# A change to a kernel

A Trainium2 kernel in Tile for eight cores. Each change is traced through the code before it is run; then its result is given, and at the end why.

## The inputs

From the reference program:

~~~python
kernel_name = 'mk_xattn_seq_d1_seqx_r4_473709'
_drawn_inputs = setup_float32
def setup_float32(seed: int=0):
    np.random.seed(seed)
    _w = jnp.asarray
    def _rec_inputs():
        import jax
        import jax.numpy as jnp
        _rk = jax.random.key(0)
        x = -0.000125 + 0.9999 * jax.random.normal(jax.random.fold_in(_rk, 1), (2, 512, 512), jnp.float32)
        _lenS = 512 - jax.random.randint(jax.random.fold_in(_rk, 7), (2,), 0, max(1, 512 // 4) + 1, jnp.int32)
        _lenS2 = 1024 - jax.random.randint(jax.random.fold_in(_rk, 8), (2,), 0, max(1, 1024 // 4) + 1, jnp.int32)
        _ctx_1024P = jax.random.normal(jax.random.fold_in(_rk, 11), (2, 16, 256), jnp.float32)
        _ctx_1024c = jax.random.dirichlet(jax.random.fold_in(_rk, 511), 0.3 * jnp.ones((16,), jnp.float32), (2, 1024))
        _ctx_1024t = jnp.einsum('bsk,bkd->bsd', _ctx_1024c, _ctx_1024P)
        _ctx_1024t = _ctx_1024t * jax.lax.rsqrt(jnp.mean(jnp.square(_ctx_1024t)) + 1e-12) * 0.953939
        ctx_1024 = 4.13588e-05 + 0.999923 * (_ctx_1024t + 0.3 * jax.random.normal(jax.random.fold_in(_rk, 611), (2, 1024, 256), jnp.float32))
        return (x, ctx_1024)
    x, ctx_1024 = _rec_inputs()
    def _L0_xattn_setup():
        import jax, jax.numpy as jnp
        import numpy as np
        EPS = 1e-06
        def _rmsnorm(x, w):
            var = jnp.mean(jnp.square(x), axis=-1, keepdims=True)
            return x * jax.lax.rsqrt(var + EPS) * w
        key = jax.random.key(0)
        ks = jax.random.split(key, 6)
        B, N, M = (4, 1024, 512)
        d_model, memory_dim = (512, 256)
        hidden_states = jax.random.normal(ks[0], (B, N, d_model), dtype=jnp.float32)
        memory = jax.random.normal(ks[1], (B, M, memory_dim), dtype=jnp.float32)
        W_mem = jax.random.normal(ks[2], (d_model, memory_dim), dtype=jnp.float32) / np.sqrt(memory_dim)
        W_gate = jax.random.normal(ks[3], (d_model, 2 * d_model), dtype=jnp.float32) / np.sqrt(2 * d_model)
        b_gate = jax.random.normal(ks[4], (d_model,), dtype=jnp.float32) * 0.01
        norm_w = jnp.ones((d_model,), dtype=jnp.float32)
        return {'hidden_states': hidden_states, 'memory': memory, 'W_mem': W_mem, 'W_gate': W_gate, 'b_gate': b_gate, 'norm_w': norm_w}
    _L0_xattn_all = _L0_xattn_setup()
    _L0_xattn_in = {k: v for k, v in _L0_xattn_all.items() if k in ('W_mem', 'W_gate', 'b_gate', 'norm_w')}
    del _L0_xattn_all
    return {'x': x, 'ctx_1024': ctx_1024, 'L0_xattn_W_mem': _L0_xattn_in['W_mem'], 'L0_xattn_W_gate': _L0_xattn_in['W_gate'], 'L0_xattn_b_gate': _L0_xattn_in['b_gate'], 'L0_xattn_norm_w': _L0_xattn_in['norm_w']}
def setup_float32(seed=0):
    import zlib
    import numpy as np
    out = dict(_drawn_inputs(seed))
    spreads = {'L0_xattn_norm_w': (1.0, 0.2)}
    factors = {'L0_xattn_b_gate': 53.777}
    for name, (base, spread) in spreads.items():
        noise = np.random.default_rng([zlib.crc32(name.encode()), seed]).standard_normal(out[name].shape)
        drawn = base * np.exp(spread * noise) if base else spread * noise
        out[name] = jnp.asarray(drawn.astype(out[name].dtype))
    for name, factor in factors.items():
        out[name] = (out[name] * factor).astype(out[name].dtype)
    return out
def setup_inputs():
    return {k: jnp.asarray(v).astype(jnp.bfloat16) for k, v in setup_float32(0).items()}
~~~

## The kernel

This version passes the check below.

~~~python
import concourse.bass as bass
import concourse.tile as tile
from concourse import mybir
from concourse.libnrt import (
    PhysicalAddress,
    get_dma_mask_from_physical,
    logical_to_physical_core_id,
)
BF = mybir.dt.bfloat16
F32 = mybir.dt.float32
ACTF = mybir.ActivationFunctionType
ALU = mybir.AluOpType
P = 128
D = 512
E = 256
M = 1024
EPS = 1e-6
def input_shard_spec():
    return {
        "x": ("core_a", ("core_b", "hbm"), None),
        "ctx_1024": ("core_a", None, None),
    }
def kernel(tc, ins, outs):
    nc = tc.nc
    x_d = ins["x"][0]
    ctx_d = ins["ctx_1024"][0]
    wm_d = ins["L0_xattn_W_mem"]
    wg_d = ins["L0_xattn_W_gate"]
    b_d = ins["L0_xattn_b_gate"]
    nw_d = ins["L0_xattn_norm_w"]
    out_d = outs[0]
    with (
        tc.tile_pool(name="sb", bufs=1) as sb,
        tc.tile_pool(name="ps", bufs=1, space=bass.MemoryType.PSUM) as ps,
    ):
        x = sb.tile([P, D], BF, name="x")
        ctx = sb.tile([P, 8, E], BF, name="ctx")
        wm = sb.tile([P, 4, E], BF, name="wm")
        wg = sb.tile([P, 4, 2 * D], BF, name="wg")
        bias = sb.tile([1, D], BF, name="bias")
        nw = sb.tile([P, D], BF, name="nw")
        nc.sync.dma_start(out=x[:], in_=x_d[:, :])
        nc.scalar.dma_start(out=wm[:], in_=wm_d[:, :].rearrange("(c p) e -> p c e", p=P))
        ctx_r = ctx_d[:, :].rearrange("(p c) e -> p c e", c=8)
        nc.sync.dma_start(out=ctx[:, 0:4, :], in_=ctx_r[:, 0:4, :])
        nc.scalar.dma_start(out=ctx[:, 4:8, :], in_=ctx_r[:, 4:8, :])
        wg_r = wg_d[:, :].rearrange("(c p) f -> p c f", p=P)
        nc.sync.dma_start(out=wg[:, :, D : 2 * D], in_=wg_r[:, :, D : 2 * D])
        nc.scalar.dma_start(out=wg[:, :, 0:D], in_=wg_r[:, :, 0:D])
        nc.sync.dma_start(out=bias[:], in_=b_d[:].unsqueeze(0))
        nc.sync.dma_start(out=nw[:], in_=nw_d[:].unsqueeze(0).to_broadcast([P, D]))
        ident = sb.tile([P, P], BF, name="ident")
        ones = sb.tile([P, P], BF, name="ones")
        mhalf = sb.tile([P, 1], F32, name="mhalf")
        nc.vector.memset(ones[:], 1.0)
        nc.gpsimd.affine_select(
            out=ident[:], in_=ones[:], compare_op=ALU.is_equal, fill=0.0, base=0,
            pattern=[[-1, P]], channel_multiplier=1,
        )
        nc.vector.memset(mhalf[:], -0.5)
        nc.scalar.preload_act_table(ACTF.Exp)
        xT = sb.tile([P, 4, P], BF, name="xT")
        xwT = sb.tile([P, 2, P], BF, name="xwT")
        ctxT = sb.tile([P, 2, M], BF, name="ctxT")
        wmT = sb.tile([P, 2, D], BF, name="wmT")
        wgT = sb.tile([P, 8, D], BF, name="wgT")
        mT = sb.tile([P, 2, D], BF, name="mT")
        t = ps.tile([P, 4, P], BF, name="t0", tag="tr", bufs=2)
        for c in range(4):
            nc.tensor.transpose(t[:, c, :], x[:, c * P : (c + 1) * P], ident[:])
        nc.vector.tensor_copy(xT[:], t[:])
        xw = ps.tile([P, 2, P], F32, name="xw", tag="misc", bufs=1)
        for eb in range(2):
            for dc in range(4):
                nc.tensor.matmul(
                    xw[:, eb, :], wm[:, dc, eb * P : (eb + 1) * P], xT[:, dc, :],
                    start=dc == 0, stop=dc == 3,
                )
        nc.vector.tensor_copy(xwT[:], xw[:])
        sc = ps.tile([P, 2, 512], F32, name="sc", tag="s", bufs=1)
        st = ps.tile([P, 8, P], F32, name="st", tag="st", bufs=1)
        mx2 = sb.tile([P, 2], F32, name="mx2")
        for h in range(2):
            t = ps.tile([P, 2, 4, P], BF, name="t1", tag="tr", bufs=2)
            for eb in range(2):
                for c in range(4):
                    nc.tensor.transpose(
                        t[:, eb, c, :], ctx[:, h * 4 + c, eb * P : (eb + 1) * P], ident[:]
                    )
            nc.vector.tensor_copy(ctxT[:, :, h * 512 : (h + 1) * 512], t[:].rearrange("p b c n -> p b (c n)"))
            for eb in range(2):
                nc.tensor.matmul(
                    sc[:, h, :], xwT[:, eb, :], ctxT[:, eb, h * 512 : (h + 1) * 512],
                    start=eb == 0, stop=eb == 1,
                )
            nc.vector.reduce_max(mx2[:, h : h + 1], sc[:, h, :], axis=mybir.AxisListType.X)
        negmx = sb.tile([P, 1], F32, name="negmx")
        nc.vector.tensor_reduce(negmx[:], mx2[:], axis=mybir.AxisListType.X, op=ALU.max, negate=True)
        diag = sb.tile([P, P], BF, name="diag")
        nc.vector.tensor_scalar_mul(diag[:], ident[:], negmx[:])
        expT = sb.tile([P, 8, P], BF, name="expT")
        for h in range(2):
            for c in range(4 * h, 4 * h + 4):
                for eb in range(2):
                    nc.tensor.matmul(
                        st[:, c, :], ctxT[:, eb, c * P : (c + 1) * P], xwT[:, eb, :],
                        start=eb == 0, stop=False,
                    )
                nc.tensor.matmul(st[:, c, :], ones[:], diag[:], start=False, stop=True)
            nc.scalar.activation(
                expT[:, 4 * h : 4 * h + 4, :], st[:, 4 * h : 4 * h + 4, :], ACTF.Exp,
                scale=1.0 / (D ** 0.5),
            )
        t = ps.tile([P, 2, 4, P], BF, name="t2", tag="tr", bufs=2)
        for eb in range(2):
            for c in range(4):
                nc.tensor.transpose(t[:, eb, c, :], wm[:, c, eb * P : (eb + 1) * P], ident[:])
        nc.vector.tensor_scalar_mul(wmT[:], t[:].rearrange("p b c n -> p b (c n)"), 0.5)
        for f in (4, 6, 0, 2):
            t = ps.tile([P, 2, 4, P], BF, name="t3", tag="tr", bufs=2)
            for j in range(2):
                for c in range(4):
                    nc.tensor.transpose(
                        t[:, j, c, :], wg[:, c, (f + j) * P : (f + j + 1) * P], ident[:]
                    )
            nc.scalar.copy(wgT[:, f : f + 2, :], t[:].rearrange("p b c n -> p b (c n)"))
        for eb in range(2):
            mp = ps.tile([P, D], F32, name="mp", tag="misc", bufs=1)
            for dc in range(4):
                nc.tensor.matmul(
                    mp[:], wm[:, dc, eb * P : (eb + 1) * P], wgT[:, 4 + dc, :],
                    start=dc == 0, stop=dc == 3,
                )
            nc.vector.tensor_copy(mT[:, eb, :], mp[:])
        cs = ps.tile([P, 3, P], F32, name="cs", tag="misc", bufs=1)
        for c in range(8):
            nc.tensor.matmul(cs[:, 2, :], ones[:], expT[:, c, :], start=c == 0, stop=c == 7)
        for eb in range(2):
            for c in range(8):
                nc.tensor.matmul(
                    cs[:, eb, :], ctx[:, c, eb * P : (eb + 1) * P], expT[:, c, :],
                    start=c == 0, stop=c == 7,
                )
        rs = sb.tile([P, P], F32, name="rs")
        nc.vector.reciprocal(rs[:], cs[:, 2, :])
        cT = sb.tile([P, 2, P], BF, name="cT")
        for eb in range(2):
            nc.vector.tensor_mul(cT[:, eb, :], cs[:, eb, :], rs[:])
        g = ps.tile([P, D], F32, name="g", tag="g", bufs=1)
        biasmm = nc.tensor.matmul(g[:], ones[0:1, :], bias[:], start=True, stop=False)
        for f in range(4):
            nc.tensor.matmul(g[:], xT[:, f, :], wgT[:, f, :], start=False, stop=False)
        for eb in range(2):
            nc.tensor.matmul(g[:], cT[:, eb, :], mT[:, eb, :], start=False, stop=eb == 1)
        mc = ps.tile([P, D], F32, name="mc", tag="s", bufs=1)
        for eb in range(2):
            nc.tensor.matmul(mc[:], cT[:, eb, :], wmT[:, eb, :], start=eb == 0, stop=eb == 1)
        th = sb.tile([P, D], F32, name="th")
        nc.scalar.activation(th[:], g[:], ACTF.Tanh, scale=0.5)
        t1 = sb.tile([P, D], BF, name="t1s")
        nc.vector.scalar_tensor_tensor(t1[:], th[:], 1.0, mc[:], op0=ALU.add, op1=ALU.mult)
        f = sb.tile([P, D], BF, name="f")
        nc.vector.tensor_add(f[:], t1[:], x[:])
        sq = sb.tile([P, D], BF, name="sq")
        ss = sb.tile([P, 1], F32, name="ss")
        nc.scalar.activation(sq[:], f[:], ACTF.Square, accum_out=ss[:])
        v = sb.tile([P, 1], F32, name="v")
        nc.vector.tensor_scalar(v[:], ss[:], 1.0 / D, EPS, op0=ALU.mult, op1=ALU.add)
        rstd = sb.tile([P, 1], F32, name="rstd")
        nc.gpsimd.tensor_tensor(rstd[:], v[:], mhalf[:], op=ALU.pow)
        o = sb.tile([P, D], BF, name="o")
        nc.vector.scalar_tensor_tensor(o[:], f[:], rstd[:], nw[:], op0=ALU.mult, op1=ALU.mult)
        out_r = out_d[:, :, :].rearrange("b (r p) d -> p b r d", p=P)
        allo = sb.tile([P, 8, D], BF, name="allo")
        with tc.collective(replica_groups=[list(range(8))], shared_outs=[allo[:]], sems=1) as cc:
            (recv,) = cc.sems
            for arm in tc.SwitchCoreId([mybir.EngineType.Pool, mybir.EngineType.SP]):
                rank = arm.logical % 8
                root_l = arm.logical - rank
                node = arm.logical // 128
                base = node * 128
                ps_ = arm.pa.phys
                pd = logical_to_physical_core_id(root_l - base, arm.node_id_4, trn_type="TRN2")
                tgt = PhysicalAddress.from_phys(pd)
                mask = get_dma_mask_from_physical(ps_, pd)
                engines = [e for e in range(16) if mask >> e & 1][:8]
                m8 = sum(1 << e for e in engines)
                cc.remote_dma(
                    allo[:, rank, :], o[:], remote_sem=recv, pid=tgt.pnc,
                    routing_id=tgt.rid, dma_engine_mask=m8,
                )
                if rank == 0:
                    cc.wait_inc(recv, 64, acquire=[allo[:]])
                    nc.sync.dma_start(out=out_r, in_=allo[:].rearrange("p (b r) d -> p b r d", b=2))
~~~

## The check

Each version is built for the chip and then run in the instruction-level simulator with its race detector on. The run must end, and the outputs must be finite and agree with the reference within bounds. A version can fail by a data race, a semaphore race, a deadlock, NaN or inf, wrong values, a read of memory that it has not written, or a refusal by the build. The simulator fills memory that was never written with NaN and refuses most reads of bytes that still belong to an earlier tile. Tile gives a tile its slot at its first write; tiles of one tag take their slots in the order in which the code first writes them, while other ready work may be reordered; a deadlock over slots is found when the kernel is built.

## Change 1, to the kernel above

~~~diff
--- before.py
+++ after.py
@@ -1,6 +1,7 @@
 import concourse.bass as bass
 import concourse.tile as tile
 from concourse import mybir
+from concourse.kernels.custom_comms.operand import DstId, remote_transfer
 from concourse.libnrt import (
     PhysicalAddress,
     get_dma_mask_from_physical,
@@ -10,16 +11,28 @@
 F32 = mybir.dt.float32
 ACTF = mybir.ActivationFunctionType
 ALU = mybir.AluOpType
+AX = mybir.AxisListType.X
+ET = mybir.EngineType
 P = 128
 D = 512
 E = 256
 M = 1024
+S = 64
 EPS = 1e-6
+SCALE = 1.0 / (D ** 0.5)
 def input_shard_spec():
     return {
         "x": ("core_a", ("core_b", "hbm"), None),
         "ctx_1024": ("core_a", None, None),
+        "L0_xattn_W_gate": (("core_a", "core_b", "hbm"), None),
     }
+def phys_of(arm, rank):
+    base = arm.logical - arm.logical % 8 - 128 * (arm.logical // 128)
+    return logical_to_physical_core_id(base + rank, arm.node_id_4, trn_type="TRN2")
+def engines_of(mask):
+    return [e for e in range(16) if mask >> e & 1]
+def bits(engines):
+    return sum(1 << e for e in engines)
 def kernel(tc, ins, outs):
     nc = tc.nc
     x_d = ins["x"][0]
@@ -36,159 +49,219 @@
         x = sb.tile([P, D], BF, name="x")
         ctx = sb.tile([P, 8, E], BF, name="ctx")
         wm = sb.tile([P, 4, E], BF, name="wm")
-        wg = sb.tile([P, 4, 2 * D], BF, name="wg")
+        wms = sb.tile([S, E], BF, name="wms")
+        wg = sb.tile([S, 2 * D], BF, name="wg")
         bias = sb.tile([1, D], BF, name="bias")
         nw = sb.tile([P, D], BF, name="nw")
         nc.sync.dma_start(out=x[:], in_=x_d[:, :])
         nc.scalar.dma_start(out=wm[:], in_=wm_d[:, :].rearrange("(c p) e -> p c e", p=P))
         ctx_r = ctx_d[:, :].rearrange("(p c) e -> p c e", c=8)
-        nc.sync.dma_start(out=ctx[:, 0:4, :], in_=ctx_r[:, 0:4, :])
-        nc.scalar.dma_start(out=ctx[:, 4:8, :], in_=ctx_r[:, 4:8, :])
-        wg_r = wg_d[:, :].rearrange("(c p) f -> p c f", p=P)
-        nc.sync.dma_start(out=wg[:, :, D : 2 * D], in_=wg_r[:, :, D : 2 * D])
-        nc.scalar.dma_start(out=wg[:, :, 0:D], in_=wg_r[:, :, 0:D])
+        for q in range(4):
+            eng = nc.sync if q % 2 == 0 else nc.scalar
+            eng.dma_start(out=ctx[:, 2 * q : 2 * q + 2, :], in_=ctx_r[:, 2 * q : 2 * q + 2, :])
+        nc.sync.dma_start(out=wg[:], in_=wg_d[:, :])
+        pid = nc.sync.partition_id()
+        nc.sync.dma_start(out=wms[:], in_=wm_d[bass.ds(pid * S, S), :])
         nc.sync.dma_start(out=bias[:], in_=b_d[:].unsqueeze(0))
         nc.sync.dma_start(out=nw[:], in_=nw_d[:].unsqueeze(0).to_broadcast([P, D]))
         ident = sb.tile([P, P], BF, name="ident")
+        identf = sb.tile([P, P], F32, name="identf")
         ones = sb.tile([P, P], BF, name="ones")
-        mhalf = sb.tile([P, 1], F32, name="mhalf")
+        onesf = sb.tile([P, P], F32, name="onesf")
+        junk = sb.tile([P, D], BF, name="junk")
         nc.vector.memset(ones[:], 1.0)
+        nc.vector.memset(junk[:], 0.0)
+        nc.vector.memset(onesf[:], 1.0)
         nc.gpsimd.affine_select(
             out=ident[:], in_=ones[:], compare_op=ALU.is_equal, fill=0.0, base=0,
             pattern=[[-1, P]], channel_multiplier=1,
         )
-        nc.vector.memset(mhalf[:], -0.5)
+        nc.gpsimd.tensor_copy(identf[:], ident[:])
         nc.scalar.preload_act_table(ACTF.Exp)
         xT = sb.tile([P, 4, P], BF, name="xT")
         xwT = sb.tile([P, 2, P], BF, name="xwT")
         ctxT = sb.tile([P, 2, M], BF, name="ctxT")
-        wmT = sb.tile([P, 2, D], BF, name="wmT")
-        wgT = sb.tile([P, 8, D], BF, name="wgT")
-        mT = sb.tile([P, 2, D], BF, name="mT")
-        t = ps.tile([P, 4, P], BF, name="t0", tag="tr", bufs=2)
-        for c in range(4):
-            nc.tensor.transpose(t[:, c, :], x[:, c * P : (c + 1) * P], ident[:])
-        nc.vector.tensor_copy(xT[:], t[:])
-        xw = ps.tile([P, 2, P], F32, name="xw", tag="misc", bufs=1)
-        for eb in range(2):
-            for dc in range(4):
-                nc.tensor.matmul(
-                    xw[:, eb, :], wm[:, dc, eb * P : (eb + 1) * P], xT[:, dc, :],
-                    start=dc == 0, stop=dc == 3,
-                )
-        nc.vector.tensor_copy(xwT[:], xw[:])
-        sc = ps.tile([P, 2, 512], F32, name="sc", tag="s", bufs=1)
-        st = ps.tile([P, 8, P], F32, name="st", tag="st", bufs=1)
-        mx2 = sb.tile([P, 2], F32, name="mx2")
-        for h in range(2):
-            t = ps.tile([P, 2, 4, P], BF, name="t1", tag="tr", bufs=2)
-            for eb in range(2):
+        slab = sb.tile([P, 8, S], BF, name="slab")
+        g2s = sb.tile([P, 4, S], BF, name="g2s")
+        wall = sb.tile([P, 8, 8, S], BF, name="wall")
+        allo = sb.tile([P, 2, 8, E], BF, name="allo")
+        cc_cm = tc.collective(
+            replica_groups=[list(range(8))], shared_outs=[wall[:], allo[:]], sems=3
+        )
+        with cc_cm as cc:
+            sem_w, sem_a, sem_b = cc.sems
+            warm = ps.tile([P, D], F32, name="warm", tag="g", bufs=1)
+            for i in range(6):
+                nc.tensor.matmul(warm[:], junk[:, 0:P], junk[:], start=True, stop=True)
+            t = ps.tile([P, 4, P], BF, name="t0", tag="tr", bufs=2)
+            for c in range(4):
+                nc.tensor.transpose(t[:, c, :], x[:, c * P : (c + 1) * P], ident[:])
+            nc.vector.tensor_copy(xT[:], t[:])
+            xw = ps.tile([P, 2, P], F32, name="xw", tag="misc", bufs=1)
+            for eb in range(2):
+                for dc in range(4):
+                    nc.tensor.matmul(
+                        xw[:, eb, :], wm[:, dc, eb * P : (eb + 1) * P], xT[:, dc, :],
+                        start=dc == 0, stop=dc == 3,
+                    )
+            nc.vector.tensor_copy(xwT[:], xw[:])
+            sc = [
+                ps.tile([P, 2, E], F32, name="sc0", tag="sc0", bufs=1),
+                ps.tile([P, 2, E], F32, name="sc1", tag="sc1", bufs=1),
+            ]
+            mx = sb.tile([P, 4], F32, name="mx")
+            for q in range(4):
+                t = ps.tile([P, 2, 2, P], BF, name="t1", tag="tr", bufs=2)
+                for c in range(2):
+                    for eb in range(2):
+                        nc.tensor.transpose(
+                            t[:, eb, c, :], ctx[:, q * 2 + c, eb * P : (eb + 1) * P], ident[:]
+                        )
+                dst = ctxT[:, :, q * E : (q + 1) * E]
+                src = t[:].rearrange("p b c n -> p b (c n)")
+                if q % 2 == 0:
+                    nc.scalar.copy(dst, src)
+                else:
+                    nc.vector.tensor_copy(dst, src)
+                s = sc[q // 2][:, q % 2, :]
+                for eb in range(2):
+                    nc.tensor.matmul(
+                        s, xwT[:, eb, :], ctxT[:, eb, q * E : (q + 1) * E],
+                        start=eb == 0, stop=eb == 1,
+                    )
+                nc.vector.reduce_max(mx[:, q : q + 1], s, axis=AX)
+            negm = sb.tile([P, 1], F32, name="negm")
+            nc.vector.tensor_reduce(negm[:], mx[:], axis=AX, op=ALU.max, negate=True)
+            nms = sb.tile([P, 1], F32, name="nms")
+            nc.vector.tensor_scalar_mul(nms[:], negm[:], SCALE)
+            ex = sb.tile([P, M], BF, name="ex")
+            expT = sb.tile([P, 8, P], BF, name="expT")
+            s2 = sb.tile([P, 2], F32, name="s2")
+            for h in range(2):
+                nc.scalar.activation(
+                    ex[:, h * 512 : (h + 1) * 512], sc[h][:].rearrange("p a n -> p (a n)"),
+                    ACTF.Exp, bias=nms[:], scale=SCALE, accum_out=s2[:, h : h + 1],
+                )
+            for h in range(2):
+                t = ps.tile([P, 4, P], BF, name="t4", tag="tr", bufs=2)
                 for c in range(4):
                     nc.tensor.transpose(
-                        t[:, eb, c, :], ctx[:, h * 4 + c, eb * P : (eb + 1) * P], ident[:]
-                    )
-            nc.vector.tensor_copy(ctxT[:, :, h * 512 : (h + 1) * 512], t[:].rearrange("p b c n -> p b (c n)"))
-            for eb in range(2):
+                        t[:, c, :], ex[:, (4 * h + c) * P : (4 * h + c + 1) * P], ident[:]
+                    )
+                nc.vector.tensor_copy(expT[:, 4 * h : 4 * h + 4, :], t[:])
+            s1 = sb.tile([P, 1], F32, name="s1")
+            nc.vector.tensor_add(s1[:], s2[:, 0:1], s2[:, 1:2])
+            rs = sb.tile([P, 1], F32, name="rs")
+            nc.vector.reciprocal(rs[:], s1[:])
+            diag = sb.tile([P, P], F32, name="diag")
+            nc.vector.tensor_scalar_mul(diag[:], identf[:], rs[:])
+            rb = ps.tile([P, P], F32, name="rb", tag="misc", bufs=1)
+            nc.tensor.matmul(rb[:], onesf[:], diag[:], start=True, stop=True)
+            rbs = sb.tile([P, P], F32, name="rbs")
+            nc.scalar.copy(rbs[:], rb[:])
+            t = ps.tile([P, 8, S], BF, name="t2", tag="sl", bufs=1)
+            for c in (4, 5, 6, 7, 0, 1, 2, 3):
+                nc.tensor.transpose(t[:, c, :], wg[:, c * P : (c + 1) * P], ident[0:S, 0:S])
+            nc.vector.tensor_copy(g2s[:], t[:, 4:8, :])
+            nc.scalar.copy(slab[:, 0:4, :], t[:, 0:4, :])
+            t = ps.tile([P, 2, S], BF, name="t3", tag="sl", bufs=1)
+            for eb in range(2):
+                nc.tensor.transpose(t[:, eb, :], wms[:, eb * P : (eb + 1) * P], ident[0:S, 0:S])
+            nc.vector.tensor_scalar_mul(slab[:, 6:8, :], t[:], 0.5)
+            mp = ps.tile([P, 2, S], F32, name="mp", tag="misc", bufs=1)
+            for eb in range(2):
+                for dc in range(4):
+                    nc.tensor.matmul(
+                        mp[:, eb, :], wm[:, dc, eb * P : (eb + 1) * P], g2s[:, dc, :],
+                        start=dc == 0, stop=dc == 3,
+                    )
+            nc.vector.tensor_copy(slab[:, 4:6, :], mp[:])
+            for arm in tc.SwitchCoreId([ET.Pool]):
+                rank = arm.logical % 8
+                me = arm.pa.phys
+                masks = [get_dma_mask_from_physical(me, phys_of(arm, r)) for r in range(8)]
+                taken, transfers = 0, []
+                for r in sorted(range(8), key=lambda r: bin(masks[r]).count("1")):
+                    use = bits(engines_of(masks[r] & ~taken)[:2])
+                    taken |= use
+                    pa = PhysicalAddress.from_phys(phys_of(arm, r))
+                    transfers.append(
+                        remote_transfer(
+                            dst_ids=[DstId(rid=pa.rid, pnc=pa.pnc)], dma_engine_mask=use,
+                            remote_sem=sem_w.sem, src=slab[:], dst=wall[:, rank],
+                        )
+                    )
+                cc.remote_dma_fused(transfers)
+            cs = ps.tile([P, 2, P], F32, name="cs", tag="misc", bufs=1)
+            cT = sb.tile([P, 2, P], BF, name="cT")
+            for eb in range(2):
+                for c in range(8):
+                    nc.tensor.matmul(
+                        cs[:, eb, :], ctx[:, c, eb * P : (eb + 1) * P], expT[:, c, :],
+                        start=c == 0, stop=c == 7,
+                    )
+                nc.vector.tensor_mul(cT[:, eb, :], cs[:, eb, :], rbs[:])
+            cc.wait_inc(sem_w, 16, acquire=[wall[:]])
+            g = ps.tile([P, 2, E], F32, name="g", tag="g", bufs=1)
+            mc = ps.tile([P, 2, E], F32, name="mc", tag="mc", bufs=1)
+            for h in range(2):
                 nc.tensor.matmul(
-                    sc[:, h, :], xwT[:, eb, :], ctxT[:, eb, h * 512 : (h + 1) * 512],
-                    start=eb == 0, stop=eb == 1,
-                )
-            nc.vector.reduce_max(mx2[:, h : h + 1], sc[:, h, :], axis=mybir.AxisListType.X)
-        negmx = sb.tile([P, 1], F32, name="negmx")
-        nc.vector.tensor_reduce(negmx[:], mx2[:], axis=mybir.AxisListType.X, op=ALU.max, negate=True)
-        diag = sb.tile([P, P], BF, name="diag")
-        nc.vector.tensor_scalar_mul(diag[:], ident[:], negmx[:])
-        expT = sb.tile([P, 8, P], BF, name="expT")
-        for h in range(2):
-            for c in range(4 * h, 4 * h + 4):
+                    g[:, h, :], ones[0:1, :], bias[:, h * E : (h + 1) * E], start=True, stop=False
+                )
+                for f in range(4):
+                    nc.tensor.matmul(
+                        g[:, h, :], xT[:, f, :], wall[:, 4 * h : 4 * h + 4, f, :],
+                        start=False, stop=False,
+                    )
+            th = sb.tile([P, D], BF, name="th")
+            t1 = sb.tile([P, D], BF, name="t1s")
+            f = sb.tile([P, D], BF, name="f")
+            fw = sb.tile([P, D], BF, name="fw")
+            sq = sb.tile([P, D], BF, name="sq")
+            ss = sb.tile([P, 2], F32, name="ss")
+            o = sb.tile([P, D], BF, name="o")
+            for h in range(2):
+                hs = slice(h * E, (h + 1) * E)
                 for eb in range(2):
                     nc.tensor.matmul(
-                        st[:, c, :], ctxT[:, eb, c * P : (c + 1) * P], xwT[:, eb, :],
-                        start=eb == 0, stop=False,
-                    )
-                nc.tensor.matmul(st[:, c, :], ones[:], diag[:], start=False, stop=True)
-            nc.scalar.activation(
-                expT[:, 4 * h : 4 * h + 4, :], st[:, 4 * h : 4 * h + 4, :], ACTF.Exp,
-                scale=1.0 / (D ** 0.5),
+                        g[:, h, :], cT[:, eb, :], wall[:, 4 * h : 4 * h + 4, 4 + eb, :],
+                        start=False, stop=eb == 1,
+                    )
+                for eb in range(2):
+                    nc.tensor.matmul(
+                        mc[:, h, :], cT[:, eb, :], wall[:, 4 * h : 4 * h + 4, 6 + eb, :],
+                        start=eb == 0, stop=eb == 1,
+                    )
+                nc.scalar.activation(th[:, hs], g[:, h, :], ACTF.Tanh, scale=0.5)
+                nc.vector.scalar_tensor_tensor(
+                    t1[:, hs], th[:, hs], 1.0, mc[:, h, :], op0=ALU.add, op1=ALU.mult
+                )
+                nc.vector.tensor_add(f[:, hs], t1[:, hs], x[:, hs])
+                nc.scalar.activation(
+                    sq[:, hs], f[:, hs], ACTF.Square, scale=D ** -0.5, accum_out=ss[:, h : h + 1]
+                )
+            nc.vector.tensor_mul(fw[:], f[:], nw[:])
+            v0 = sb.tile([P, 1], F32, name="v0")
+            nc.gpsimd.tensor_scalar_add(v0[:], ss[:, 0:1], EPS)
+            rstd = sb.tile([P, 1], F32, name="rstd")
+            nc.gpsimd.tensor_scalar(
+                rstd[:], ss[:, 1:2], v0[:], -0.5, op0=ALU.add, op1=ALU.pow
             )
-        t = ps.tile([P, 2, 4, P], BF, name="t2", tag="tr", bufs=2)
-        for eb in range(2):
-            for c in range(4):
-                nc.tensor.transpose(t[:, eb, c, :], wm[:, c, eb * P : (eb + 1) * P], ident[:])
-        nc.vector.tensor_scalar_mul(wmT[:], t[:].rearrange("p b c n -> p b (c n)"), 0.5)
-        for f in (4, 6, 0, 2):
-            t = ps.tile([P, 2, 4, P], BF, name="t3", tag="tr", bufs=2)
-            for j in range(2):
-                for c in range(4):
-                    nc.tensor.transpose(
-                        t[:, j, c, :], wg[:, c, (f + j) * P : (f + j + 1) * P], ident[:]
-                    )
-            nc.scalar.copy(wgT[:, f : f + 2, :], t[:].rearrange("p b c n -> p b (c n)"))
-        for eb in range(2):
-            mp = ps.tile([P, D], F32, name="mp", tag="misc", bufs=1)
-            for dc in range(4):
-                nc.tensor.matmul(
-                    mp[:], wm[:, dc, eb * P : (eb + 1) * P], wgT[:, 4 + dc, :],
-                    start=dc == 0, stop=dc == 3,
-                )
-            nc.vector.tensor_copy(mT[:, eb, :], mp[:])
-        cs = ps.tile([P, 3, P], F32, name="cs", tag="misc", bufs=1)
-        for c in range(8):
-            nc.tensor.matmul(cs[:, 2, :], ones[:], expT[:, c, :], start=c == 0, stop=c == 7)
-        for eb in range(2):
-            for c in range(8):
-                nc.tensor.matmul(
-                    cs[:, eb, :], ctx[:, c, eb * P : (eb + 1) * P], expT[:, c, :],
-                    start=c == 0, stop=c == 7,
-                )
-        rs = sb.tile([P, P], F32, name="rs")
-        nc.vector.reciprocal(rs[:], cs[:, 2, :])
-        cT = sb.tile([P, 2, P], BF, name="cT")
-        for eb in range(2):
-            nc.vector.tensor_mul(cT[:, eb, :], cs[:, eb, :], rs[:])
-        g = ps.tile([P, D], F32, name="g", tag="g", bufs=1)
-        biasmm = nc.tensor.matmul(g[:], ones[0:1, :], bias[:], start=True, stop=False)
-        for f in range(4):
-            nc.tensor.matmul(g[:], xT[:, f, :], wgT[:, f, :], start=False, stop=False)
-        for eb in range(2):
-            nc.tensor.matmul(g[:], cT[:, eb, :], mT[:, eb, :], start=False, stop=eb == 1)
-        mc = ps.tile([P, D], F32, name="mc", tag="s", bufs=1)
-        for eb in range(2):
-            nc.tensor.matmul(mc[:], cT[:, eb, :], wmT[:, eb, :], start=eb == 0, stop=eb == 1)
-        th = sb.tile([P, D], F32, name="th")
-        nc.scalar.activation(th[:], g[:], ACTF.Tanh, scale=0.5)
-        t1 = sb.tile([P, D], BF, name="t1s")
-        nc.vector.scalar_tensor_tensor(t1[:], th[:], 1.0, mc[:], op0=ALU.add, op1=ALU.mult)
-        f = sb.tile([P, D], BF, name="f")
-        nc.vector.tensor_add(f[:], t1[:], x[:])
-        sq = sb.tile([P, D], BF, name="sq")
-        ss = sb.tile([P, 1], F32, name="ss")
-        nc.scalar.activation(sq[:], f[:], ACTF.Square, accum_out=ss[:])
-        v = sb.tile([P, 1], F32, name="v")
-        nc.vector.tensor_scalar(v[:], ss[:], 1.0 / D, EPS, op0=ALU.mult, op1=ALU.add)
-        rstd = sb.tile([P, 1], F32, name="rstd")
-        nc.gpsimd.tensor_tensor(rstd[:], v[:], mhalf[:], op=ALU.pow)
-        o = sb.tile([P, D], BF, name="o")
-        nc.vector.scalar_tensor_tensor(o[:], f[:], rstd[:], nw[:], op0=ALU.mult, op1=ALU.mult)
-        out_r = out_d[:, :, :].rearrange("b (r p) d -> p b r d", p=P)
-        allo = sb.tile([P, 8, D], BF, name="allo")
-        with tc.collective(replica_groups=[list(range(8))], shared_outs=[allo[:]], sems=1) as cc:
-            (recv,) = cc.sems
-            for arm in tc.SwitchCoreId([mybir.EngineType.Pool, mybir.EngineType.SP]):
+            nc.vector.tensor_scalar_mul(o[:], fw[:], rstd[:])
+            out_r = out_d[:, :, :].rearrange("b (r p) (h d) -> h p b r d", p=P, h=2)
+            for arm in tc.SwitchCoreId([ET.Pool, ET.SP]):
                 rank = arm.logical % 8
-                root_l = arm.logical - rank
-                node = arm.logical // 128
-                base = node * 128
-                ps_ = arm.pa.phys
-                pd = logical_to_physical_core_id(root_l - base, arm.node_id_4, trn_type="TRN2")
-                tgt = PhysicalAddress.from_phys(pd)
-                mask = get_dma_mask_from_physical(ps_, pd)
-                engines = [e for e in range(16) if mask >> e & 1][:8]
-                m8 = sum(1 << e for e in engines)
-                cc.remote_dma(
-                    allo[:, rank, :], o[:], remote_sem=recv, pid=tgt.pnc,
-                    routing_id=tgt.rid, dma_engine_mask=m8,
-                )
+                pd = phys_of(arm, 0)
+                pa = PhysicalAddress.from_phys(pd)
+                m8 = bits(engines_of(get_dma_mask_from_physical(arm.pa.phys, pd))[:8])
+                for h, sem in enumerate((sem_a, sem_b)):
+                    cc.remote_dma(
+                        allo[:, h, rank, :], o[:, h * E : (h + 1) * E], remote_sem=sem,
+                        pid=pa.pnc, routing_id=pa.rid, dma_engine_mask=m8,
+                    )
                 if rank == 0:
-                    cc.wait_inc(recv, 64, acquire=[allo[:]])
-                    nc.sync.dma_start(out=out_r, in_=allo[:].rearrange("p (b r) d -> p b r d", b=2))
+                    for h, sem in enumerate((sem_a, sem_b)):
+                        cc.wait_inc(sem, 64, acquire=[allo[:, h]])
+                        nc.sync.dma_start(
+                            out=out_r[h], in_=allo[:, h].rearrange("p (b r) d -> p b r d", b=2)
+                        )
~~~

### Trace

1. The hunks in order.
   - Header: `remote_transfer`, `DstId`, `S = 64`, `SCALE`. `L0_xattn_W_gate` is split eight ways on dim 0. Mask helpers are added.
   - Loads: `wg` becomes [64, 1024], `wms` [64, 256] is read at `pid * S`, and `ctx` comes in four quarters.
   - Constants: `identf`, `onesf` and `junk` are new; `mhalf` goes.
   - Collective: it now encloses the compute, with `wall` and `allo` shared and three semaphores.
   - Scores: tags `sc0`, `sc1`; softmax is row-wise with `accum_out`, then `ex` is transposed. `rb` is in `misc`.
   - Slab: `t2`, `t3` in tag `sl`, `mp` in `misc`, a fused send on `sem_w`, and a wait for 16.
   - Tail: `g` and `mc` are [P, 2, 256] F32, worked in halves. The output goes in two sends on `sem_a` and `sem_b`.

2. Do the PSUM tags fit in 8 banks? `tr` 2 (largest tile 1 KiB), `misc` 1, `g` 1, `sc0` 1, `sc1` 1, `sl` 1 (8*64*2 = 1 KiB), `mc` 1. That is 8. The space is exactly used and legal.

3. Are the new sources written first? `junk` is memset before the warm matmuls. `identf` is copied on GpSimd from `ident`, SBUF to SBUF. `wms` and `wg` come by DMA. Slab slots: 0:4 from the ScalarE copy, 4:6 from `mp`, 6:8 from `t3`, so all 8 are written before the send. `s2` columns 0 and 1 are both written by `accum_out`. Nothing unwritten is read.

4. Is the row softmax the same function? `nms` is -max*SCALE, so Exp gives exp(SCALE*(s - max)). `diag` holds rs on the diagonal, and `onesf` transposed times `diag` gives rb[m, n] = rs[n]. `cs[:, eb, :]` has queries along its columns, so multiplying by `rbs` scales each query. For q = 0, c = 1, `ctxT` columns 128:256 hold `ctx[:, 1]`; for q = 3, c = 1, columns 896:1024 hold `ctx[:, 7]`. Block 4h+c of `ex` lines up with `ctx[:, 4h+c, :]` in the `cs` matmuls. The values agree.

5. Is the weight layout right? Rank r holds rows 64r to 64r+63 of W_gate. Slot c of its slab is the transpose of columns 128c onward. `g[:, h, :]` reads `wall[:, 4h : 4h+4, f, :]`, which is 4*64 = 256 columns: for h = 0 outputs 0..255, for h = 1 outputs 256..511. `mp` sums over d of wm[d, e] times the second half of W_gate, through `g2s`, as before. Slots 6 and 7 hold 0.5 times the transposed W_mem rows. The layout closes.

6. Do the semaphore counts add up? The earlier code waits for 64 with 8 senders on 8 engines each, so one increment per engine. Now each destination gets 2 engines from each of 8 senders: 16, provided each greedy pick finds two free engines. The masks are computed by code that is not printed. The earlier 8-engine picks toward core 0 show at least 8 per mask there; for the other routes nothing printed decides. `sem_a` and `sem_b` are separate and each get 8*8 = 64, matching their waits. `wall` is acquired before it is used, and `allo[:, h]` before each output DMA.

7. Are the smaller accumulation groups sound in shared banks? `sc[q // 2]` holds two groups, but quarter 0 is complete before quarter 1 starts; clearing bits leaves the data. `mp` finishes eb = 0 before eb = 1, and so does `cs`. `mc` finishes h = 0 before h = 1. All of these groups are closed one after another, so they hold.

8. Is `g` also one group after another? The tile is 2*256*4 = 2048 bytes, exactly one bank, and both halves span all four quadrants. The first loop issues, for h = 0, `ones[0:1, :], bias[...], start=True, stop=False`, then four matmuls with `start=False, stop=False`. Group 0 is left open. Then h = 1 issues its bias matmul with `start=True` into `g[:, 1, :]`.

9. What does that start do to half 0? The Trainium skill's PSUM page says a first matmul clears the written bits of the whole 2 KiB bank in the quadrants it writes, and that a later matmul without the flag overwrites where the bit is clear. So columns 0..255 keep bias + x-part as data, with bits clear. Group 1 then sets only columns 256..511. In the second loop, h = 0, eb = 0, `g[:, 0, :]` with `start=False` finds clear bits and overwrites; eb = 1 adds. Half 0 ends as the `cT`-`mT` term alone. Half 1 still has bits set and sums correctly.

10. Would another schedule save it? If both bias matmuls went ahead of the `wall` matmuls, the h = 1 start would still clear half 0, and its first x matmul would drop the bias. Only starting half 1 before half 0 would move the loss to half 1. No order with both starts in this bank keeps both halves, unless one group finishes first; code order has both x-parts before the `cT` parts.

11. Is the loss large enough? The x-part sums 512 terms of scale 1/32, about 0.7 in spread, and the bias is about 0.54. Losing both shifts the sigmoid gate by roughly 0.2 on columns 0..255 of every row, multiplying a context term that is a sizeable fraction of x. Everything stays finite, since tanh is bounded. Such an error is well above bf16 rounding, and it also enters the row norm.

12. Is the rest of the tail legal? The GpSimd `tensor_scalar` reads SBUF only. Each Square uses `scale=D ** -0.5`, so ss0 + ss1 + EPS is the mean plus EPS, raised to -0.5. VectorE operations on `mc` take one PSUM input. ScalarE reading `g[:, 0, :]` against TensorE writing `g[:, 1, :]` in the same bank is serialized by Tile's bank tracking. These close.

13. Weighing: the engine masks rest on unseen code and are only a possible fault. The two open groups in the bank of `g` are met on the written order every time, raise no error, and give finite wrong numbers. The forecast is wrong values.

Verdict before the run: it gives wrong values (chance of passing: 4 in 100).

### Result

The version was refused by the build.

~~~text
AssertionError: tensor_scalar on nc.gpsimd: op0=add and op1=pow must each be one of bypass, add, subtract, mult, max, min, is_equal, is_gt, is_ge, is_le, is_lt, the Pool engine's TENSOR_SCALAR op set (neuron-cc: NCC_IXCG966 "Instruction engine check failed (Pool)"; a bit-vector op pair is a Vector-engine-only form there, NCC_IBIR766). not_equal and the bit-vector ops run on nc.vector.tensor_scalar; divide, pow, mod and abs_max on neither engine's tensor_scalar
~~~

## Trying a fix

The message refuses `nc.gpsimd.tensor_scalar` with `op0=ALU.add, op1=ALU.pow`: both ops must be in Pool's TENSOR_SCALAR set, which has add but not pow. The change brought this in where it fused the second half-sum and the power -0.5 into `rstd`; step 12 wrongly closed that line. VectorE's `tensor_scalar` has no pow either. The passing kernel takes the power by `nc.gpsimd.tensor_tensor` with `mhalf`, so a repair must restore that constant and add the halves separately. No other `tensor_scalar` uses pow.

Behind it stands the fault of steps 8 and 9: the second bias matmul's `start=True` clears the written bits of half 0's open group in the one bank of `g`. One start must serve both halves; a single 512-column bias matmul supplies it without another bank.

~~~diff
--- before.py
+++ after.py
@@ -73,4 +73,6 @@
         nc.vector.memset(junk[:], 0.0)
         nc.vector.memset(onesf[:], 1.0)
+        mhalf = sb.tile([P, 1], F32, name="mhalf")
+        nc.vector.memset(mhalf[:], -0.5)
         nc.gpsimd.affine_select(
             out=ident[:], in_=ones[:], compare_op=ALU.is_equal, fill=0.0, base=0,
@@ -205,8 +207,8 @@
             g = ps.tile([P, 2, E], F32, name="g", tag="g", bufs=1)
             mc = ps.tile([P, 2, E], F32, name="mc", tag="mc", bufs=1)
-            for h in range(2):
-                nc.tensor.matmul(
-                    g[:, h, :], ones[0:1, :], bias[:, h * E : (h + 1) * E], start=True, stop=False
-                )
+            nc.tensor.matmul(
+                g[:].rearrange("p a n -> p (a n)"), ones[0:1, :], bias[:], start=True, stop=False
+            )
+            for h in range(2):
                 for f in range(4):
                     nc.tensor.matmul(
@@ -245,7 +247,7 @@
             nc.gpsimd.tensor_scalar_add(v0[:], ss[:, 0:1], EPS)
             rstd = sb.tile([P, 1], F32, name="rstd")
-            nc.gpsimd.tensor_scalar(
-                rstd[:], ss[:, 1:2], v0[:], -0.5, op0=ALU.add, op1=ALU.pow
-            )
+            v = sb.tile([P, 1], F32, name="v")
+            nc.gpsimd.tensor_tensor(v[:], ss[:, 1:2], v0[:], op=ALU.add)
+            nc.gpsimd.tensor_tensor(rstd[:], v[:], mhalf[:], op=ALU.pow)
             nc.vector.tensor_scalar_mul(o[:], fw[:], rstd[:])
             out_r = out_d[:, :, :].rearrange("b (r p) (h d) -> h p b r d", p=P, h=2)
~~~

Pool now runs add and pow as `tensor_tensor`, the form that already built with `mhalf`. The one bias matmul fills all 512 columns of `g` and sets their bits, so every later matmul into either half adds. PSUM stays at 8 banks; SBUF gains two [P, 1] tiles. The two output sends come after the refused line and are untried, and the engine masks behind the count of 16 are not printed. These leave a moderate risk. Chance of passing: 77 in 100.

The patched version stopped with an error in the simulator.

~~~text
concourse.bass_interp.WorkerFailure: Worker process crashed during simulation: 1 (exit code 1), 2 (exit code 1), 3 (exit code 1), 4 (exit code 1), 5 (exit code 1), 6 (exit code 1), 7 (exit code 1), 8 (exit code 1)
Worker 1 raised RuntimeError: I-820: start=False matmul into g_794 outside an open accumulation group in that PSUM bank (none started, already stopped, or the data belongs to another group): missing start=True?
(The other workers' errors are in this exception's `raised`, and on stderr.)
~~~

### A second try, on top of the first

The run shows the power cured: the build passed. The first patch fell short in `g`. It opened one group over the bank with a single `start=True`, but kept `stop=eb == 1`, which now falls twice. In the second loop, h = 0, eb = 1 stops the group; the next matmul into `g`, h = 1, eb = 0, has `start=False`. That fits I-820, a matmul outside an open accumulation group, "already stopped". The message names worker 1 and `g_794`, and is otherwise not detailed.

A stop at h = 1 alone would leave Tanh reading half 0 from an open group. Here each half gets its own start and stop, with both open at once, so each needs its own bank. Tag `sc0` is free after the first Exp: the second half can take that slot.

~~~diff
--- before.py
+++ after.py
@@ -205,13 +205,16 @@
                 nc.vector.tensor_mul(cT[:, eb, :], cs[:, eb, :], rbs[:])
             cc.wait_inc(sem_w, 16, acquire=[wall[:]])
-            g = ps.tile([P, 2, E], F32, name="g", tag="g", bufs=1)
+            g = [
+                ps.tile([P, E], F32, name="g0", tag="g", bufs=1),
+                ps.tile([P, E], F32, name="g1", tag="sc0", bufs=1),
+            ]
             mc = ps.tile([P, 2, E], F32, name="mc", tag="mc", bufs=1)
-            nc.tensor.matmul(
-                g[:].rearrange("p a n -> p (a n)"), ones[0:1, :], bias[:], start=True, stop=False
-            )
-            for h in range(2):
+            for h in range(2):
+                nc.tensor.matmul(
+                    g[h][:], ones[0:1, :], bias[:, h * E : (h + 1) * E], start=True, stop=False
+                )
                 for f in range(4):
                     nc.tensor.matmul(
-                        g[:, h, :], xT[:, f, :], wall[:, 4 * h : 4 * h + 4, f, :],
+                        g[h][:], xT[:, f, :], wall[:, 4 * h : 4 * h + 4, f, :],
                         start=False, stop=False,
                     )
@@ -227,5 +230,5 @@
                 for eb in range(2):
                     nc.tensor.matmul(
-                        g[:, h, :], cT[:, eb, :], wall[:, 4 * h : 4 * h + 4, 4 + eb, :],
+                        g[h][:], cT[:, eb, :], wall[:, 4 * h : 4 * h + 4, 4 + eb, :],
                         start=False, stop=eb == 1,
                     )
@@ -235,5 +238,5 @@
                         start=eb == 0, stop=eb == 1,
                     )
-                nc.scalar.activation(th[:, hs], g[:, h, :], ACTF.Tanh, scale=0.5)
+                nc.scalar.activation(th[:, hs], g[h][:], ACTF.Tanh, scale=0.5)
                 nc.vector.scalar_tensor_tensor(
                     t1[:, hs], th[:, hs], 1.0, mc[:, h, :], op0=ALU.add, op1=ALU.mult
~~~

Each half of `g` now opens, adds and stops in its own bank, and Tanh reads it after its stop. PSUM stays at 8 banks. The second tile waits for the readers of `sc0`, the two row maxima and the first Exp, none of which depends on `g`, so no slot deadlock arises. Still untested are the final values and the output sends with their counts of 64, a small remaining risk. Chance of passing: 85 in 100.

The patched version passed the check.

The run confirms that the build accepts the power and that the values, races and counts of this build pass; it was not run on a chip. The patch cures both faults and gives up the fused sum and power. The separate banks were not tested alone. "One start must serve both halves" and "each needs its own bank" are false: finishing half 0 before starting half 1 in one bank would also serve. "A repair must restore that constant" is too strict as well: a VectorE reciprocal followed by a Sqrt on ScalarE is another route to `rstd`.

## Why change 1 failed

The deciding rule is the build's own, printed in the message: both ops of a Pool `tensor_scalar` must come from that instruction's set, which lacks `pow`. An op legal in one Pool instruction kind is not thereby legal in another. Before the change the exponent was a tile in a Pool tensor_tensor, a form that the build accepts, and that protected the power.

The second rule concerns accumulation groups. By the Trainium skill's PSUM page, two groups open in one bank and quadrant cannot both clear the written bits. In this kernel the simulator also asks that a matmul without `start=True` fall inside an open group, so the first patch's one start followed by a stop per half is refused. On silicon the stop flag has no observable effect by the same page, so only the checker objects to the first patch's sums. In the last patch each half has its own bank, start and stop, which meets both rules.

On a chip. The build refuses this version, so no program exists and nothing reaches a chip.

The trace in hindsight. Step 12 is false in its conclusion "These close." Its sentence "The GpSimd `tensor_scalar` reads SBUF only." is true but does not make the instruction legal. The step tested the operands' memory and the value, then closed without testing `op1=ALU.pow` against the instruction. Step 1 recorded "`mhalf` goes" but not that the power moved to another instruction kind. The diff prints both forms, so the new pairing was visible as untried.

Step 13 then ranked a run-time fault first, although a build refusal precedes every run. Its words "raise no error" are sound for silicon only: the simulator also checks accumulation groups, as I-820 shows, so a run of the change's `g` might have stopped instead of giving wrong values; no run tested this.

Steps 8 and 9 name a second fault, which holds by the Trainium skill's PSUM page. No run tested it as the change wrote it: the build refused that version, and the simulator's error arose from the first patch's single start with two stops. The patched version does not have it, since its two halves are separate tiles under tags `g` and `sc0`, and two live tiles never share a bank.

To carry over. When a change moves arithmetic into another instruction kind, check every op code against the set which that kind accepts on its engine, as well as the operands' memory: on Pool, `pow` passes in tensor_tensor and is refused in tensor_scalar. When a repair merges two accumulation groups of one bank, recount the stops as well as the starts.
